# A change to a kernel

A Trainium2 kernel in raw Bass. Each change is traced through the code before it is run; then its result is given, and at the end why.

## The inputs

The reference program's inputs, by name, type and shape:

~~~text
x: float32 [3750, 256]
src: int32 [120000]
dst: int32 [120000]
edge_type_8: int32 [120000]
L0_gnn_conv_weights: float32 [8, 4, 256, 64]
L0_gnn_attn_l: float32 [8, 4, 64]
L0_gnn_attn_r: float32 [8, 4, 64]
L0_gnn_h_bias: float32 [256]
L0_mix_w_qkv: float32 [256, 1536]
L0_mix_w_out: float32 [512, 256]
L0_mix_b_out: float32 [256]
L0_ffn_attention_mask: float32 [8, 1, 1, 512]
L0_ffn_wr: float32 [256, 1]
L0_ffn_br: float32 [1]
L0_ffn_w1: float32 [256, 1024]
L0_ffn_b1: float32 [1024]
L0_ffn_w2: float32 [1024, 256]
L0_ffn_b2: float32 [256]
~~~

## The kernel

This version passes the check below. Parts that the changes do not touch are left out, as marked.

~~~python
import concourse.bass as bass
from concourse import mybir
from contextlib import ExitStack
NODES, DIM = 3750, 256
P = 128
NODE_TILES = -(-NODES // P)
NODES_PAD = NODE_TILES * P
RELS, HEADS, HEAD_DIM = 8, 4, 64
HEAD_COLS = HEAD_DIM + 1
ROW = HEADS * HEAD_COLS
EDGES = 120000
CHUNK_COLS = 15
SLOTS = 3
CHUNK_EDGES = P * CHUNK_COLS
CHUNKS = -(-EDGES // CHUNK_EDGES)
EDGES_PAD = CHUNKS * CHUNK_EDGES
CE = CHUNK_COLS * HEADS
MIX_HEADS, MIX_DIM = 8, 64
INNER = MIX_HEADS * MIX_DIM
HIDDEN = 4 * DIM
HID_TILES = HIDDEN // P
SELECTED = NODES // 2 - 1
GROUP_TILES = 3
GROUPS = NODE_TILES // GROUP_TILES
GROUP_TOKENS = GROUP_TILES * P
ITERS = CHUNKS // SLOTS
KV_ITERS = NODE_TILES // 2
MIX_ITERS = ITERS - KV_ITERS
MIX_TILES = NODE_TILES // MIX_ITERS
SEARCH_ROW = 336
SEARCH_ROWS = EDGES_PAD // SEARCH_ROW
PART_EDGES = EDGES_PAD // P
PIECE = 105
PIECES = PART_EDGES // PIECE
EPS = 1e-5
SLOPE = 0.2
BIG = 1e38
# ... lines 38 to 40 left out
def gps_layer(nc, a, out):
    f32, i32, bf16 = mybir.dt.float32, mybir.dt.int32, mybir.dt.bfloat16
    ALU, ACT, AX = mybir.AluOpType, mybir.ActivationFunctionType, mybir.AxisListType
    ds = bass.ds
    ctx = ExitStack()
    with ctx:
        def sb(name, shape, dt=f32, where=ctx):
            return where.enter_context(nc.sbuf_tensor(name, shape, dt))
        def sem(name):
            return ctx.enter_context(nc.semaphore(name))
        def dram(name, shape):
            return nc.dram_tensor(name, shape, f32, kind="Internal").ap()
# ... lines 53 to 68 left out
        ET = CHUNKS * CHUNK_COLS
# ... lines 70 to 80 left out
        psum = ctx.enter_context(nc.psum_tensor("psum", [P, 8, 512], f32))
        def tile_of(tensor, t):
            return tensor[:, ds(t, 1), :].rearrange("p o d -> p (o d)")
        def moments(dve, then, lo, hi, eps=EPS):
            b, t, u, m = bn[:, lo:hi], ln_t[:, lo:hi], ln_u[:, lo:hi], ln_mean[:, lo:hi]
            dve.tensor_tensor(t, b[:, :, 1], b[:, :, 4], ALU.subtract)
            dve.tensor_tensor(u, b[:, :, 2], b[:, :, 5], ALU.add)
            then(dve.tensor_tensor(m, b[:, :, 1], b[:, :, 4], ALU.add))
            dve.tensor_scalar(m, m, 0.5, None, ALU.mult)
            then(dve.tensor_tensor(t, t, t, ALU.mult))
            then(dve.tensor_scalar(u, u, 1.0 / DIM, eps, ALU.mult, ALU.add))
            then(dve.scalar_tensor_tensor(u, t, 0.25, u, ALU.mult, ALU.add))
        row_first_in, flat_in, edges_in, conv_in = (sem(n) for n in ("row_first_in", "flat_in", "edges_in", "conv_in"))
        attn_in = [sem("attn_l_in"), sem("attn_r_in")]
        x_in = [sem("x_in0"), sem("x_in1"), sem("x_in2")]
        const_ready, setup_done, std_ready = sem("const_ready"), sem("setup_done"), sem("std_ready")
        xn_ready, xt_psum, xt_ready = sem("xn_ready"), sem("xt_psum"), sem("xt_ready")
        logit_psum, logit_ready, logits_stored = sem("logit_psum"), sem("logit_ready"), sem("logits_stored")
        feat_psum, feat_ready = sem("feat_psum"), sem("feat_ready")
        store = [sem("store0"), sem("store1")]
        zeroed, rows_found = sem("zeroed"), [sem("rows_found0"), sem("rows_found1")]
        firsts_shifted, scattered, start_in = sem("firsts_shifted"), sem("scattered"), sem("start_in")
        piece_in, piece_done, piece_stored = [sem("piece_in0"), sem("piece_in1")], sem("piece_done"), [sem("piece_stored0"), sem("piece_stored1")]
        tile_seen, staged_seen = sem("tile_seen"), sem("staged_seen")
        HALF = NODE_TILES // 2
        LOGITS = RELS * HEADS
        LOGIT_TILES = 6
        X_PARTS = 3
        PART_TILES = NODE_TILES // X_PARTS
        marks = {}
        with ExitStack() as st:
# ... lines 112 to 116 left out
            xn = sb("xn", [P, LOGIT_TILES, DIM], f32, st)
            xt = sb("xt", [P, LOGIT_TILES, 2, P], f32, st)
            zeros = sb("zeros", [P, PART_EDGES // 3], f32, st)
            pieces = sb("pieces", [P, 3, PIECE * LOGITS], f32, st)
# ... lines 121 to 144 left out
            def _(dve):
                done = [0]
                def then(ins):
                    done[0] += 1
                    ins.then_inc(setup_done, 1)
                    dve.wait_ge(setup_done, done[0])
# ... lines 151 to 164 left out
                def search_rows(h):
                    ts = slice(h * HALF, (h + 1) * HALF)
                    then(dve.tensor_tensor(lower_row, row_first[:].unsqueeze(1).to_broadcast([P, HALF, SEARCH_ROWS]),
                                           node_id[:, ts].unsqueeze(2).to_broadcast([P, HALF, SEARCH_ROWS]), ALU.is_lt))
                    then(dve.tensor_reduce(row_of[:, ts], lower_row, AX.X, ALU.add))
                    then(dve.tensor_scalar(row_of[:, ts], row_of[:, ts], -1.0, 0.0, ALU.add, ALU.max))
                    then(dve.tensor_copy(row_idx[:, ts], row_of[:, ts]))
                    marks["rows %d" % h] = done[0]
# ... lines 173 to 217 left out
                then(dve.tensor_tensor(next_mask[:], dst, after, ALU.is_equal))
                def cols(tile):
                    return tile.rearrange("p (t c) -> p t c", c=CHUNK_COLS)
                for mask, open_, pass_, run, edge, far, order in (
                        (prev_mask, prev_open, prev_pass, first_run, 0, CHUNK_COLS - 1, 1),
# ... lines 223 to 239 left out
                for i in range(PIECES):
                    z = i % 2
                    piece = pieces[:, z].rearrange("p (e j) -> p e j", j=LOGITS)
                    picked = pieces[:, 2].rearrange("p (e j) -> p e j", j=LOGITS)
                    part = slice(i * PIECE, (i + 1) * PIECE)
                    dve.tensor_tensor(kind_is[:], kind_f[:, part].unsqueeze(2).to_broadcast([P, PIECE, RELS]),
                                      kind_no[:].unsqueeze(1).to_broadcast([P, PIECE, RELS]), ALU.is_equal)
                    dve.wait_ge(piece_in[z], 16 * (i // 2 + 1))
                    for j in range(LOGITS):
                        last = dve.tensor_tensor_scan(out=piece[:, :, j], data0=keep[:, part], data1=piece[:, :, j],
                                                      initial=carry[:, j:j + 1], op0=ALU.mult, op1=ALU.add)
                    then(last)
# ... lines 252 to 295 left out
            def _(pool):
                pool.memset(ident[:], 0.0).then_inc(const_ready, 1)
                for tile, pattern, step in ((iota_free, [[1, P]], 0), (block_base, [[P, NODE_TILES + 1]], 0),
                                            (node_id, [[P, NODE_TILES]], 1), (kind_no, [[1, RELS]], 0)):
                    pool.iota(tile[:], pattern=pattern, base=0, channel_multiplier=step,
                              allow_small_or_imprecise_dtypes=True).then_inc(const_ready, 1)
                pool.wait_ge(const_ready, 5)
                pool.affine_select(out=ident[:], in_=ident[:], compare_op=ALU.not_equal, fill=1.0, base=0,
                                   pattern=[[-1, P]], channel_multiplier=1).then_inc(const_ready, 2)
                def gather(out_, table_, idx, rows_, signal):
                    pool.indirect_dma_start(out=out_, out_offset=None, in_=table_,
                                            in_offset=bass.IndirectOffsetOnAxis(ap=idx, axis=0),
                                            bounds_check=rows_ - 1, oob_is_err=True).then_inc(signal, 16)
                for t in range(NODE_TILES):
                    if t % HALF == 0:
# ... lines 311 to 321 left out
            def _(act):
# ... lines 323 to 328 left out
                def norm(t, u):
                    act.wait_ge(xt_psum, t + 1)
                    nc.scalar.activation(xn[:, u], tile_of(x_res, t), ACT.Identity, bias=ln_shift[:, ds(t, 1)],
                                         scale=ln_rstd[:, ds(t, 1)]).then_inc(xn_ready, 1)
                def evacuate(n, u):
                    act.wait_ge(xt_psum, n + 1 + LOGIT_TILES)
                    nc.scalar.copy(xt[:, u], psum[:, u, 0:2 * P].rearrange("p (k n) -> p k n", k=2)).then_inc(xt_ready, 1)
                def logit_tiles(i, ahead=True):
                    for u in range(LOGIT_TILES):
                        evacuate(i * LOGIT_TILES + u, u)
                    for u in range(LOGIT_TILES if ahead else 0):
                        norm((i + 1) * LOGIT_TILES + u, u)
                    act.wait_ge(logit_psum, i + 1)
                    nc.scalar.copy(er_all[:, ds(i * LOGIT_TILES, LOGIT_TILES), :].rearrange("p t j -> p (t j)"),
                                   psum[:, 6, 0:LOGIT_TILES * LOGITS]).then_inc(logit_ready, 1)
                for u in range(LOGIT_TILES):
# ... lines 345 to 348 left out
                def norm2(t, u):
                    act.wait_ge(xt_psum, t + NODE_TILES + LOGIT_TILES - 1)
                    nc.scalar.activation(xn[:, u], tile_of(x_res, t), ACT.Identity, bias=ln_shift[:, ds(t, 1)],
                                         scale=ln_rstd[:, ds(t, 1)]).then_inc(xn_ready, 1)
                def tile(t, u, ahead):
                    if ahead:
                        norm2(t + 1, 1 - u)
                    act.wait_ge(store[u], (t // 2 if isinstance(t, int) else i_now[0]) * 16 + 16)
                    for r in range(RELS):
                        act.wait_ge(feat_psum, RELS * t + r + 1)
                        nc.scalar.copy(table[:, u, r], psum[:, 2 + r % 4, 0:ROW]).then_inc(feat_ready, 1)
                        if r == RELS // 2 and ahead:
                            evacuate(t + 1 + NODE_TILES, 1 - u)
                    act.wait_ge(feat_ready, RELS * t + RELS + 4)
                    act.dma_start(features.rearrange("(t n r) c -> t n (r c)", r=RELS, n=P)[ds(t, 1)].rearrange("o n c -> (o n) c"),
                                  table[:, u].rearrange("p r c -> p (r c)")).then_inc(store[u], 16)
# ... lines 365 to 367 left out
                with act.Fori(0, NODE_TILES // 2 - 1) as i:
                    i_now[0] = i
                    for u in range(2):
                        tile(i * 2 + u, u, True)
                tile(NODE_TILES - 2, 0, True)
                tile(NODE_TILES - 1, 1, False)
                for u in range(2):
                    act.wait_ge(store[u], 16 * (NODE_TILES // 2) + 16)
            @block.tensor
            def _(pe):
                pe.sem_inc(xt_psum, LOGIT_TILES)
                pe.wait_ge(const_ready, 7)
                pe.sem_inc(logit_ready, 1)
                def transposes(t, u):
                    pe.wait_ge(xn_ready, t + 1)
                    for k in range(2):
                        last = nc.tensor.transpose(psum[:, u, k * P:(k + 1) * P], xn[:, u, k * P:(k + 1) * P], ident[:])
                    last.then_inc(xt_psum, 1)
                pe.wait_ge(setup_done, marks["dst weights"])
                with pe.Fori(0, NODE_TILES // LOGIT_TILES) as i:
                    for u in range(LOGIT_TILES):
                        transposes(i * LOGIT_TILES + u, u)
                    pe.wait_ge(logit_ready, i + 1)
                    for u in range(LOGIT_TILES):
                        pe.wait_ge(xt_ready, i * LOGIT_TILES + u + 1)
                        for k in range(2):
                            last = nc.tensor.matmul(psum[:, 6, u * LOGITS:(u + 1) * LOGITS], xt[:, u, k], conv_er[:, k],
                                                    start=(k == 0), stop=(k == 1))
                    last.then_inc(logit_psum, 1)
                def tile(t, u, ahead):
                    pe.wait_ge(xt_ready, t + NODE_TILES + 1)
                    for r in range(RELS):
                        pe.wait_ge(feat_ready, RELS * t + r + 1)
                        for k in range(2):
                            last = nc.tensor.matmul(psum[:, 2 + r % 4, 0:ROW], xt[:, u, k],
                                                    conv[:, k, r * HEADS:(r + 1) * HEADS, :].rearrange("p h c -> p (h c)"),
                                                    start=(k == 0), stop=(k == 1))
                        last.then_inc(feat_psum, 1)
                        if r == RELS // 4 and ahead:
                            transposes(t + 1 + NODE_TILES, 1 - u)
                transposes(NODE_TILES, 0)
                pe.wait_ge(setup_done, marks["src weights"])
                with pe.Fori(0, NODE_TILES // 2 - 1) as i:
                    for u in range(2):
                        tile(i * 2 + u, u, True)
                tile(NODE_TILES - 2, 0, True)
                tile(NODE_TILES - 1, 1, False)
        PREP = 12
        gathered = [sem(f"gathered{u}") for u in range(SLOTS)]
        er_in = [sem(f"er_in{u}") for u in range(SLOTS)]
        idx_staged, chunk_free, chunk_done, prep, er_seen = (sem(n) for n in ("idx_staged", "chunk_free", "chunk_done", "prep", "er_seen"))
        decay_psum, masks_ready, masks_free, masks_psum, tails_psum, masks_copied, carries_psum, exp_ready = sem("decay_psum"), sem("masks_ready"), sem("masks_free"), sem("masks_psum"), sem("tails_psum"), sem("masks_copied"), sem("carries_psum"), sem("exp_ready")
        onehot_ready, sums_psum = sem("onehot_ready"), sem("sums_psum")
        first_step, extra_added = sem("first_step"), sem("extra_added")
        main_init, mixw_in, bias_in, centred = sem("main_init"), sem("mixw_in"), sem("bias_in"), sem("centred")
        xnb_ready, xtb_psum, xtb_ready, kv_psum = sem("xnb_ready"), sem("xtb_psum"), sem("xtb_ready"), sem("kv_psum")
        squares_ready, v_ready, var_ready, stdb_ready = sem("squares_ready"), sem("v_ready"), sem("var_ready"), sem("stdb_ready")
        rk_ready, k_ready, dots_psum, dots_added = sem("rk_ready"), sem("k_ready"), sem("dots_psum"), sem("dots_added")
        wq_psum, wq_ready, g_psum, g_ready, eff_psum, eff_ready = (sem(n) for n in ("wq_psum", "wq_ready", "g_psum", "g_ready", "eff_psum", "eff_ready"))
        dots_masked, mix_psum, mix_added = sem("dots_masked"), sem("mix_psum"), sem("mix_added")
        PAIRS = MIX_HEADS // 2
        TAILS, SMALL, SUMS, MORE, KEYS, VALUES = 0, 1, 2, 5, 6, 7
        with ExitStack() as st:
            rows = sb("rows", [P, SLOTS, CHUNK_COLS, ROW], f32, st)
            er = sb("er", [P, SLOTS, CHUNK_COLS, HEADS], f32, st)
            idx_now = sb("idx_now", [P, SLOTS, CHUNK_COLS], i32, st)
            onehot = sb("onehot", [P, SLOTS + 1, CHUNK_COLS, P], f32, st)
            e = sb("e", [P, CE], f32, st)
            lin = sb("lin", [P, CE], f32, st)
            mask_f = sb("mask_f", [P, SLOTS, CE], f32, st)
            mask_b = sb("mask_b", [P, SLOTS, CE], f32, st)
            max_f = sb("max_f", [P, CE], f32, st)
            max_b = sb("max_b", [P, CE], f32, st)
            seg_max = sb("seg_max", [P, CE], f32, st)
            reach_f = sb("reach_f", [P, CE], f32, st)
            reach_b = sb("reach_b", [P, CE], f32, st)
            pass_now = sb("pass_now", [P, SLOTS, 2, HEADS], f32, st)
            pass_t = sb("pass_t", [HEADS, 2 * P], f32, st)
            carry_f = sb("carry_f", [HEADS, SLOTS, P + 1], f32, st)
            carry_b = sb("carry_b", [HEADS, P + 1], f32, st)
            from_prev = sb("from_prev", [P, HEADS], f32, st)
            ones_row = sb("ones_row", [P, CE], f32, st)
            arg = sb("arg", [P, CE + HEADS], f32, st)
            ex = sb("ex", [P, CE + HEADS], f32, st)
            decay = sb("decay", [1, SLOTS, HEADS], f32, st)
            factor = sb("factor", [P, HEADS], f32, st)
            wqkv = sb("wqkv", [P, 2, 3 * INNER], f32, st)
            wout = sb("wout", [P, PAIRS, DIM], f32, st)
            bias = sb("bias", [1, 2, DIM], f32, st)
            bsum = sb("bsum", [1, DIM], f32, st)
            ones_b = sb("ones_b", [1, P], f32, st)
            hmean = sb("hmean", [P, 2, 2 * MIX_HEADS], f32, st)
            xn = sb("xnb", [P, 2, DIM], f32, st)
            xt = sb("xtb", [P, 2, 2, P], f32, st)
            kv_work = sb("kv_work", [P, 6, INNER], f32, st)
            squares, ks, vs = kv_work[:, 0:2], kv_work[:, 2:4], kv_work[:, 4:6]
            wqt = kv_work[:, 0:2].rearrange("p a n -> p (a n)").rearrange("p (a k n) -> p a k n", a=PAIRS, k=2)
            g = kv_work[:, 2:4].rearrange("p a n -> p (a n)").rearrange("p (a n) -> p a n", a=PAIRS)
# ... lines 466 to 472 left out
            def schedule(each):
                eng, body, between = each
                with eng.Fori(0, KV_ITERS) as i:
                    for u in range(SLOTS):
                        body(i * SLOTS + u, i, u, "kv", True)
                between()
                with eng.Fori(KV_ITERS, ITERS - 1) as i:
                    for u in range(SLOTS):
                        body(i * SLOTS + u, i, u, "mix", True)
                for u in range(SLOTS):
                    body((ITERS - 1) * SLOTS + u, ITERS - 1, u, "mix", u < SLOTS - 1)
            def mix_tiles(i, u):
                for j in range(2 * u, min(2 * u + 2, MIX_TILES)):
                    yield (i - KV_ITERS) * MIX_TILES + j, j % 2
            @block.sync
            def _(sp):
                sp.dma_start(wqkv[:], a["wqkv"].rearrange("(k p) n -> p k n", p=P)).then_inc(mixw_in, 16)
                sp.dma_start(wout[:], a["wout"].rearrange("(k p) n -> p k n", p=P)).then_inc(mixw_in, 16)
                sp.dma_start(bias[:, 0], a["h_bias"].rearrange("(o n) -> o n", o=1)).then_inc(bias_in, 16)
# ... lines 492 to 501 left out
            def _(pool):
                pool.sem_inc(chunk_free, SLOTS)
                with pool.Fori(0, ITERS) as i:
                    for u in range(SLOTS):
# ... lines 506 to 510 left out
                        for c in range(CHUNK_COLS):
                            pool.indirect_dma_start(out=rows[:, u, c], out_offset=None, in_=features,
                                                    in_offset=bass.IndirectOffsetOnAxis(ap=idx_now[:, u, c:c + 1], axis=0),
                                                    bounds_check=NODES_PAD * RELS - 1, oob_is_err=True).then_inc(gathered[u], 16)
            def hc(tile, n=CE):
                return tile[:, 0:n].rearrange("p (h c) -> p h c", h=HEADS)
            def by_head(edge_data, t):
                return edge_data[:, ds(t * CHUNK_COLS, CHUNK_COLS)].unsqueeze(1).to_broadcast([P, HEADS, CHUNK_COLS])
            @block.vector
            def _(dve):
# ... lines 521 to 532 left out
                dve.wait_ge(mixw_in, 32)
                wkv = [wqkv[:, k, INNER:3 * INNER].rearrange("p (h d) -> p h d", d=MIX_DIM) for k in range(2)]
                for k in range(2):
                    dve.tensor_reduce(hmean[:, k], wkv[k], AX.X, ALU.add).then_inc(centred, 1)
# ... lines 537 to 544 left out
                def after(t, n):
                    dve.wait_ge(prep, PREP * t + n)
# ... lines 547 to 560 left out
                def across(t, u):
                    dve.wait_ge(tails_psum, t + 1)
                    dve.tensor_tensor_scan(out=carry_f[:, u, 1:P + 1], data0=pass_t[:, 0:P], data1=psum[0:HEADS, TAILS, 0:P],
                                           initial=carry_f[:, u, 0:1], op0=ALU.add, op1=ALU.max)
                    dve.tensor_tensor_scan(out=carry_b[:, 0:P][:, ::-1], data0=pass_t[:, P:2 * P][:, ::-1],
                                           data1=psum[0:HEADS, TAILS, P:2 * P][:, ::-1],
                                           initial=-BIG, op0=ALU.add, op1=ALU.max).then_inc(prep, 1)
# ... lines 568 to 589 left out
                def blocks(t, u):
                    for j in range(0 if u == 0 else 2, 3):
                        first_of[u + j] = dve.value_load(last_block[P - 1:P, ds(t + j, 1)], min_val=0, max_val=NODE_TILES - 1)
                    return first_of[u], first_of[u + 1], first_of[u + 2]
                def one_hot(z, t, b):
                    dve.scalar_tensor_tensor(onehot[:, z], iota_free[:].unsqueeze(1).to_broadcast([P, CHUNK_COLS, P]),
                                             block_base[:, ds(b, 1)],
                                             dst_f[:, ds(t * CHUNK_COLS, CHUNK_COLS)].unsqueeze(2).to_broadcast([P, CHUNK_COLS, P]),
                                             ALU.add, ALU.is_equal).then_inc(onehot_ready, 1)
                def block_sums(b):
                    return acc[:, ds(b, 1)].rearrange("p o h c -> p (o h) c")
                def get_factor(t):
                    dve.wait_ge(first_step, 2 * t + 1)
                    dve.wait_ge(decay_psum, t + 1)
                    dve.tensor_scalar(factor[:], psum[:, SMALL, 16:16 + HEADS], 1.0, None, ALU.add).then_inc(first_step, 1)
                def add_first(t, u, b):
                    dve.wait_ge(sums_psum, t + b + 1)
                    dve.wait_ge(first_step, 2 * t + 2)
                    dve.wait_ge(extra_added, b + 1)
                    sums = block_sums(b)
                    for h in range(HEADS):
                        last = dve.scalar_tensor_tensor(sums[:, h, :], sums[:, h, :], factor[:, h:h + 1],
                                                        psum[:, SUMS + u, h * HEAD_COLS:(h + 1) * HEAD_COLS], ALU.mult, ALU.add)
                    last.then_inc(first_step, 1)
                def add_last(t, first, last):
                    with dve.If(first < last):
                        dve.wait_ge(sums_psum, t + last + 1)
                        dve.tensor_tensor(block_sums(last), block_sums(last),
                                          psum[:, MORE, 0:ROW].rearrange("p (h c) -> p h c", h=HEADS), ALU.add).then_inc(extra_added, 1)
                def kv_variance(k, z):
                    dve.wait_ge(squares_ready, 2 * k + 2)
                    dve.tensor_reduce(kv_var[:], squares.rearrange("p a (h d) -> p (a h) d", d=MIX_DIM), AX.X,
                                      ALU.add).then_inc(var_ready, 1)
                    dve.wait_ge(var_ready, 3 * k + 1)
                    dve.tensor_scalar(kv_var[:], kv_var[:], 1.0 / MIX_DIM, EPS, ALU.mult, ALU.add).then_inc(var_ready, 1)
                    dve.wait_ge(var_ready, 3 * k + 2)
                    dve.tensor_tensor(kv_prod[:], kv_var[:, 0:MIX_HEADS], kv_var[:, MIX_HEADS:], ALU.mult).then_inc(var_ready, 1)
                def kv_scale(k, z):
                    dve.wait_ge(stdb_ready, k + 1)
                    dve.reciprocal(rk[:], rk[:]).then_inc(rk_ready, 1)
                    dve.wait_ge(rk_ready, k + 1)
                    keys = ks[:, z].rearrange("p (h d) -> p h d", d=MIX_DIM)
                    dve.tensor_tensor(keys, keys, rk[:].unsqueeze(2).to_broadcast([P, MIX_HEADS, MIX_DIM]), ALU.mult).then_inc(k_ready, 1)
                def kv_add(n):
                    dve.wait_ge(dots_psum, n + 1)
                    flat_dots = dots[:].rearrange("p a b -> p (a b)")
                    dve.tensor_tensor(flat_dots, flat_dots, psum[:, TAILS, :], ALU.add).then_inc(dots_added, 1)
# ... lines 637 to 639 left out
                numerators(0, 0)
                def body(t, i, u, phase, more):
                    before, first, last = blocks(t, u)
                    k = i * 2 + u - 1
# ... lines 644 to 656 left out
                    if more:
                        one_hot((u + 1) % SLOTS, t + 1, last)
                        with dve.If(last < first + 2):
                            across(t + 1, (u + 1) % SLOTS)
                    if phase == "kv" and u:
                        kv_variance(k, u - 1)
                    if more:
# ... lines 664 to 667 left out
                    dve.sem_inc(chunk_done, 1)
                    if phase == "kv" and u:
                        kv_scale(k, u - 1)
                    if phase == "kv" and u != 1:
                        kv_add(i * 2 + u // 2)
                def between():
                    kv_add(NODE_TILES)
                    dve.wait_ge(dots_added, NODE_TILES + 2)
                    for lo in (0, MIX_DIM):
                        dve.tensor_scalar(dots_diag[lo:lo + MIX_DIM, :, lo:lo + MIX_DIM], dots[lo:lo + MIX_DIM, :, lo:lo + MIX_DIM],
                                          1.0 / NODES, None, ALU.mult).then_inc(dots_masked, 1)
                    dve.wait_ge(g_psum, 1)
                    dve.tensor_copy(g.rearrange("p a b -> p (a b)").rearrange("p (a b) -> p a b", a=2), psum[:, KEYS:KEYS + 2, :]).then_inc(g_ready, 1)
                    dve.wait_ge(eff_psum, 1)
                    dve.tensor_copy(eff[:].rearrange("p a b -> p (a b)"), psum[:, TAILS, :]).then_inc(eff_ready, 1)
                def mixed_body(t, i, u, phase, more):
                    body(t, i, u, phase, more)
                    if phase == "mix":
                        pair = list(mix_tiles(i, u))
                        dve.wait_ge(mix_psum, pair[-1][0] + 1)
                        for n, z in pair:
                            dve.tensor_tensor(tile_of(x_res, n), tile_of(x_res, n), psum[:, VALUES, z * DIM:(z + 1) * DIM],
                                              ALU.add).then_inc(mix_added, 1)
                schedule((dve, mixed_body, between))
                add_last(CHUNKS - 1, first_of[SLOTS], first_of[SLOTS + 1])
            @block.scalar
            def _(act):
                def norm(n, t, z):
                    act.wait_ge(xtb_psum, n + 1)
                    nc.scalar.activation(xn[:, z], tile_of(x_res, t), ACT.Identity, bias=ln_shift[:, ds(t, 1)],
                                         scale=ln_rstd[:, ds(t, 1)]).then_inc(xnb_ready, 1)
                def evacuate(n, through, z, bank, at):
                    act.wait_ge(xtb_psum, through + 2)
                    nc.scalar.copy(xt[:, z], psum[:, bank, at:at + 2 * P].rearrange("p (k n) -> p k n", k=2)).then_inc(xtb_ready, 1)
                def masks(t, u):
                    nc.scalar.copy(hc(mask_f[:, u]), by_head(prev_mask, t))
                    nc.scalar.copy(hc(mask_b[:, u]), by_head(next_mask, t))
                    nc.scalar.copy(pass_now[:, u, 0], prev_pass[:, ds(t, 1)].to_broadcast([P, HEADS]))
                    nc.scalar.copy(pass_now[:, u, 1], next_pass[:, ds(t, 1)].to_broadcast([P, HEADS])).then_inc(masks_ready, 1)
                def open_masks(t):
                    act.wait_ge(masks_psum, t + 1)
                    nc.scalar.copy(pass_t[:], psum[0:HEADS, TAILS, 2 * P:4 * P]).then_inc(masks_copied, 1)
                def exponentials(t, u):
                    act.wait_ge(prep, PREP * t + 2)
                    act.sem_inc(masks_free, 1)
                    nc.scalar.copy(rows[:, u, :, HEAD_DIM::HEAD_COLS], ones_row[:].rearrange("p (c h) -> p c h", h=HEADS))
                    act.wait_ge(prep, PREP * t + 10)
                    nc.scalar.activation(ex[:], arg[:], ACT.Exp).then_inc(exp_ready, 1)
                act.wait_ge(main_init, 8)
                masks(0, 0)
                open_masks(0)
                masks(1, 1)
                exponentials(0, 0)
                def body(t, i, u, phase, more):
                    k = i * 2 + u
                    ahead = more and (u < SLOTS - 2 or not isinstance(t, int))
                    pair = [(n + NODE_TILES, n, z) for n, z in mix_tiles(i, u)] if phase == "mix" else []
                    if phase == "kv" and u < 2:
                        norm(k, k, u)
                    for n, tile, z in pair:
                        norm(n, tile, z)
                    if more:
                        open_masks(t + 1)
                    if phase == "kv" and u < 2:
                        evacuate(k, k + 1, u, VALUES, 0)
                    for n, tile, z in pair:
                        evacuate(n, pair[-1][0] + 1, z, KEYS, z * DIM)
                    if more:
                        exponentials(t + 1, (u + 1) % SLOTS)
                    if ahead:
                        masks(t + 2, (u + 2) % SLOTS)
                    if phase == "kv" and u:
                        act.wait_ge(var_ready, 3 * (k - 1) + 3)
                        nc.scalar.activation(rk[:], kv_prod[:], ACT.Sqrt).then_inc(stdb_ready, 1)
                    if phase == "kv" and u < 2:
                        act.wait_ge(kv_psum, k + 1)
                        for j in range(2):
                            nc.scalar.activation(squares[:, j], psum[:, KEYS + j, :], ACT.Square).then_inc(squares_ready, 1)
                        nc.scalar.copy(ks[:, u], psum[:, KEYS, :])
                        nc.scalar.copy(vs[:, u], psum[:, VALUES, :]).then_inc(v_ready, 1)
                def between():
                    act.wait_ge(wq_psum, 1)
                    nc.scalar.copy(wqt.rearrange("p a k n -> p (a k n)").rearrange("p (b n) -> p b n", b=2),
                                   psum[:, KEYS:KEYS + 2, :]).then_inc(wq_ready, 1)
                schedule((act, body, between))
            @block.tensor
            def _(pe):
                pe.sem_inc(xtb_psum, 2)
                pe.sem_inc(mix_added, 1)
                pe.sem_inc(chunk_done, 1)
                pe.sem_inc(v_ready, 1)
                pe.sem_inc(k_ready, 1)
                pe.wait_ge(main_init, 8)
                def mask_tails(t, u):
                    pe.wait_ge(masks_ready, t + 1)
                    for j in range(2):
                        last = nc.tensor.matmul(psum[0:HEADS, TAILS, (2 + j) * P:(3 + j) * P], pass_now[:, u, j], ident[:], start=True, stop=True)
                    last.then_inc(masks_psum, 1)
                def tails(t):
                    pe.wait_ge(prep, PREP * t + 4)
                    pe.wait_ge(masks_copied, t + 1)
                    for j, tile in enumerate((hc(max_f)[:, :, CHUNK_COLS - 1], hc(max_b)[:, :, 0])):
                        last = nc.tensor.matmul(psum[0:HEADS, TAILS, j * P:(j + 1) * P], tile, ident[:], start=True, stop=True)
                    last.then_inc(tails_psum, 1)
                def carries(t, u):
                    pe.wait_ge(prep, PREP * t + 6)
                    nc.tensor.matmul(psum[:, SMALL, 0:HEADS], carry_f[:, u, 0:P], ident[0:HEADS, 0:HEADS], start=True, stop=True)
                    nc.tensor.matmul(psum[:, SMALL, HEADS:2 * HEADS], carry_b[:, 1:P + 1], ident[0:HEADS, 0:HEADS],
                                     start=True, stop=True).then_inc(carries_psum, 1)
                def products(n, z):
                    pe.wait_ge(v_ready, n + 1)
                    pe.wait_ge(k_ready, n + 1)
                    for j in range(PAIRS):
                        last = nc.tensor.matmul(psum[:, TAILS, j * P:(j + 1) * P], vs[:, z, j * P:(j + 1) * P],
                                                ks[:, z, j * P:(j + 1) * P], start=True, stop=True)
                    last.then_inc(dots_psum, 1)
                def step(t, u, b, z, bank, between=lambda c: None):
                    pe.wait_ge(onehot_ready, t + b + 1)
                    if z < SLOTS:
                        pe.wait_ge(prep, PREP * t + PREP)
                    for c in range(CHUNK_COLS):
                        last = nc.tensor.matmul(psum[:, bank, 0:ROW], onehot[:, z, c], rows[:, u, c],
                                                start=(c == 0), stop=(c == CHUNK_COLS - 1))
                        between(c)
                    last.then_inc(sums_psum, 1)
                first_of = {}
                mask_tails(0, 0)
                tails(0)
                carries(0, 0)
                pe.wait_ge(centred, 6)
                def transposes(n, z, bank, at):
                    pe.wait_ge(xnb_ready, n + 1)
                    for j in range(2):
                        last = nc.tensor.transpose(psum[:, bank, at + j * P:at + (j + 1) * P], xn[:, z, j * P:(j + 1) * P], ident[:])
                    last.then_inc(xtb_psum, 1)
                def body(t, i, u, phase, more):
                    if u == 0:
                        first_of[0] = pe.value_load(last_block[P - 1:P, ds(t + 1, 1)], min_val=0, max_val=NODE_TILES - 1)
                    first_of[u + 1] = pe.value_load(last_block[P - 1:P, ds(t + 2, 1)], min_val=0, max_val=NODE_TILES - 1)
                    first, last_b = first_of[u], first_of[u + 1]
                    k = i * 2 + u
                    pair = list(mix_tiles(i, u)) if phase == "mix" else []
                    def mix():
                        if pair:
                            pe.wait_ge(mix_added, pair[0][0] + 1)
                        for n, z in pair:
                            pe.wait_ge(xtb_ready, n + NODE_TILES + 1)
                            nc.tensor.matmul(psum[:, VALUES, z * DIM:(z + 1) * DIM], ones_b[:], bsum[:], start=True, stop=False)
                            for half in range(2):
                                last = nc.tensor.matmul(psum[:, VALUES, z * DIM:(z + 1) * DIM], xt[:, z, half], eff[:, half],
                                                        start=False, stop=(half == 1))
                            last.then_inc(mix_psum, 1)
                    def between_products(c):
                        if c == 7:
                            pe.wait_ge(chunk_done, t + 1)
                            nc.tensor.matmul(psum[:, SMALL, 16:16 + HEADS], onehot[0:1, u, 0, :], decay[:, u],
                                             start=True, stop=True).then_inc(decay_psum, 1)
                        if more and c == 0:
                            if phase == "kv" and u != 2:
                                pe.wait_ge(dots_added, i * 2 + u + 1)
                            mask_tails(t + 1, (u + 1) % SLOTS)
                        if more and c == 3:
                            tails(t + 1)
                        if c == 5 and phase == "kv" and u < 2:
                            transposes(k, u, VALUES, 0)
                        if c == 5:
                            for n, z in pair:
                                transposes(n + NODE_TILES, z, KEYS, z * DIM)
                        if more and c == 8:
                            carries(t + 1, (u + 1) % SLOTS)
                        if c == CHUNK_COLS - 4 and phase == "kv" and u != 1:
                            products(i * 2 + u // 2, 1 - u // 2)
                        if c == CHUNK_COLS - 2:
                            mix()
                    step(t, u, first, u, SUMS + u, between_products)
                    with pe.If(first < last_b):
                        with pe.Fori(first + 1, last_b + 1) as b:
                            step(t, u, b, SLOTS, MORE)
                    pe.wait_ge(sums_psum, t + last_b + 1)
                    pe.sem_inc(chunk_free, 1)
                    if phase == "kv" and u < 2:
                        pe.wait_ge(xtb_ready, k + 1)
                        for j in range(2):
                            for half in range(2):
                                last = nc.tensor.matmul(psum[:, KEYS + j, :], xt[:, u, half], wqkv[:, half, (1 + j) * INNER:(2 + j) * INNER],
                                                        start=(half == 0), stop=(half == 1))
                        last.then_inc(kv_psum, 1)
                def between():
                    pe.wait_ge(dots_added, NODE_TILES + 1)
                    products(NODE_TILES, 1)
                    for j in range(PAIRS):
                        for half in range(2):
                            n = (2 * j + half) * P
                            last = nc.tensor.transpose(psum[:, KEYS + n // 512, n % 512:n % 512 + P], wqkv[:, half, j * P:(j + 1) * P], ident[:])
                    last.then_inc(wq_psum, 1)
                    pe.wait_ge(dots_masked, 2)
                    pe.wait_ge(wq_ready, 1)
                    for j in range(PAIRS):
                        n = j * DIM
                        last = nc.tensor.matmul(psum[:, KEYS + n // 512, n % 512:n % 512 + DIM], dots_diag[:, j], wout[:, j], start=True, stop=True)
                    last.then_inc(g_psum, 1)
                    pe.wait_ge(g_ready, 1)
                    for half in range(2):
                        for j in range(PAIRS):
                            last = nc.tensor.matmul(psum[:, TAILS, half * DIM:(half + 1) * DIM], wqt[:, j, half], g[:, j],
                                                    start=(j == 0), stop=(j == PAIRS - 1))
                    last.then_inc(eff_psum, 1)
                    pe.wait_ge(eff_ready, 1)
                schedule((pe, body, between))
        tail_step, ln2_std, wts_in, small_in = sem("tail_step"), sem("ln2_std"), sem("wts_in"), sem("small_in")
        wt_psum, wt_ready, w_stored, w_row_in = sem("wt_psum"), sem("wt_ready"), sem("w_stored"), sem("w_row_in")
        xf_staged, xf_psum, xf_ready = sem("xf_staged"), sem("xf_psum"), sem("xf_ready")
        h_psum, h_ready, y_psum, y_ready, ones_ready = (sem(n) for n in ("h_psum", "h_ready", "y_psum", "y_ready", "ones_ready"))
        out_ready, out_stored = sem("out_ready"), sem("out_stored")
        LN_PARTS = ((0, GROUP_TILES), (GROUP_TILES, 3 * GROUP_TILES), (3 * GROUP_TILES, NODE_TILES))
        OUT_TILES = 5
        with ExitStack() as st:
            w1 = sb("w1", [P, 2, HIDDEN], f32, st)
            w2 = sb("w2", [P, HID_TILES, DIM], f32, st)
            b1 = sb("b1", [P, HID_TILES], f32, st)
            wr = sb("wr", [P, DIM], f32, st)
            br = sb("br", [P, 1], f32, st)
            b2 = sb("b2", [1, DIM], f32, st)
# ... lines 891 to 910 left out
            def _(dve):
                done = [0]
                def then(ins):
                    done[0] += 1
                    ins.then_inc(tail_step, 1)
                    dve.wait_ge(tail_step, done[0])
                x_heads = flat_x.rearrange("p (t d) -> p t d", d=HEAD_DIM)
                then(dve.tensor_scalar(rden[:], heads[:, :, HEAD_DIM], 1e-30, None, ALU.max))
                then(dve.reciprocal(rden[:], rden[:]))
                for part, (lo, hi) in enumerate(LN_PARTS):
                    hs = slice(lo * HEADS, hi * HEADS)
                    then(dve.tensor_tensor(heads[:, hs, 0:HEAD_DIM], heads[:, hs, 0:HEAD_DIM],
# ... lines 923 to 930 left out
                    moments(dve, then, lo, hi)
                    marks["variance %d" % part] = done[0]
                    dve.wait_ge(ln2_std, part + 1)
                    then(dve.reciprocal(ln_rstd[:, lo:hi], ln_rstd[:, lo:hi]))
                    with dve.Fori(lo // GROUP_TILES, hi // GROUP_TILES) as i:
# ... lines 936 to 939 left out
                    done[0] += hi - lo
                    marks["xn %d" % part] = done[0]
                    dve.wait_ge(tail_step, done[0])
                dve.wait_ge(small_in, 64)
# ... lines 944 to 996 left out
            def _(pool):
                pool.memset(ones[:], 1.0).then_inc(ones_ready, 1)
                pool.memset(lower[:], 1.0).then_inc(ones_ready, 1)
                pool.wait_ge(ones_ready, 2)
                pool.affine_select(out=lower[:], in_=lower[:], compare_op=ALU.is_gt, fill=0.0, base=0,
                                   pattern=[[-1, P]], channel_multiplier=1).then_inc(ones_ready, 1)
            @block.scalar
            def _(act):
                def root(part):
                    lo, hi = LN_PARTS[part]
                    act.wait_ge(tail_step, marks["variance %d" % part])
                    nc.scalar.activation(ln_rstd[:, lo:hi], ln_u[:, lo:hi], ACT.Sqrt).then_inc(ln2_std, 1)
                def stage(g):
                    for j in range(GROUP_TILES):
                        act.wait_ge(xf_psum, GROUP_TILES * g + j + 1)
                        nc.scalar.copy(xf[:, j], tile_of(xn2, g * GROUP_TILES + j)).then_inc(xf_staged, 1)
                def evacuate(g):
                    for j in range(GROUP_TILES):
                        act.wait_ge(xf_psum, GROUP_TILES * g + j + 1 + GROUP_TILES)
                        nc.scalar.copy(xft[:, :, j * P:(j + 1) * P], psum[:, j % 2, 0:2 * P].rearrange("p (k n) -> p k n", k=2)).then_inc(xf_ready, 1)
                def group(g, more=True, part=None):
                    for c in range(HID_TILES):
                        if c == HID_TILES // 2 and part is not None:
                            root(part)
                            act.wait_ge(tail_step, marks["xn %d" % part])
                        if c == HID_TILES // 2 and more:
                            stage(g + 1)
                        act.wait_ge(h_psum, HID_TILES * g + c + 1)
# ... lines 1025 to 1028 left out
                    for j in range(GROUP_TILES):
                        act.wait_ge(y_psum, GROUP_TILES * g + j + 1)
                        nc.scalar.copy(tile_of(y_all, g * GROUP_TILES + j), psum[:, 4 + j % 2, 0:DIM]).then_inc(y_ready, 1)
                root(0)
                act.wait_ge(tail_step, marks["xn 0"])
                stage(0)
                evacuate(0)
                act.wait_ge(small_in, 64)
                group(0, part=1)
                group(1)
                group(2, part=2)
                act.wait_ge(wt_psum, 1)
                nc.scalar.copy(weight_t[:], psum[0:NODE_TILES, 7, 0:P]).then_inc(wt_ready, 1)
                with act.Fori(3, GROUPS - 1) as g:
                    group(g)
                group(GROUPS - 1, False)
            @block.tensor
            def _(pe):
                pe.sem_inc(xf_psum, GROUP_TILES)
                def transposes(g):
                    for j in range(GROUP_TILES):
                        pe.wait_ge(xf_staged, GROUP_TILES * g + j + 1)
                        if j == 2:
                            pe.wait_ge(xf_ready, GROUP_TILES * g + 1)
                        for k in range(2):
                            last = nc.tensor.transpose(psum[:, j % 2, k * P:(k + 1) * P], xf[:, j, k * P:(k + 1) * P], ident[:])
                        last.then_inc(xf_psum, 1)
                def group(g, more=True):
                    pe.wait_ge(xf_ready, GROUP_TILES * g + GROUP_TILES)
                    for c in range(HID_TILES):
                        if c >= 2:
                            pe.wait_ge(h_ready, HID_TILES * g + c - 1)
                        for k in range(2):
                            last = nc.tensor.matmul(psum[:, 2 + c % 2, 0:GROUP_TOKENS], w1[:, k, c * P:(c + 1) * P], xft[:, k],
                                                    start=(k == 0), stop=(k == 1))
                        last.then_inc(h_psum, 1)
# ... lines 1065 to 1067 left out
                    for j in range(GROUP_TILES):
                        if j == 2:
                            pe.wait_ge(y_ready, GROUP_TILES * g + 1)
                        nc.tensor.matmul(psum[:, 4 + j % 2, 0:DIM], ones[:], b2[:], start=True, stop=False)
                        for c in range(HID_TILES):
                            last = nc.tensor.matmul(psum[:, 4 + j % 2, 0:DIM], hid[:, c, j * P:(j + 1) * P], w2[:, c],
                                                    start=False, stop=(c == HID_TILES - 1))
                        last.then_inc(y_psum, 1)
# ... lines 1076 to 1081 left out
                pe.wait_ge(tail_step, marks["weight"])
                nc.tensor.matmul(psum[0:NODE_TILES, 7, 0:P], weight[:], ident[:], start=True, stop=True).then_inc(wt_psum, 1)
                with pe.Fori(3, GROUPS - 1) as g:
                    group(g)
                group(GROUPS - 1, False)
def kernel(x, src, dst, edge_type_8, L0_gnn_conv_weights, L0_gnn_attn_l, L0_gnn_attn_r, L0_gnn_h_bias,
# ... lines 1088 to 1092 left out
    def chunks(values, fill):
        padded = np.full(EDGES_PAD, fill, values.dtype)
        padded[:EDGES] = values
        return padded
    def lay(padded):
        return padded.reshape(CHUNKS, P, CHUNK_COLS).transpose(1, 0, 2).reshape(P, -1)
    src, dst, kind = (np.asarray(v) for v in (src, dst, edge_type_8))
    dst_pad = chunks(dst, NODES_PAD - 1)
    before = np.concatenate([np.full(1, -1, dst.dtype), dst_pad[:-1]])
    after = np.concatenate([dst_pad[1:], np.full(1, -1, dst.dtype)])
# ... lines 1103 to 1105 left out
    arrays = {
# ... lines 1107 to 1113 left out
        "h_bias": np.asarray(L0_gnn_h_bias), "b_out": np.asarray(L0_mix_b_out),
        "wqkv": np.asarray(L0_mix_w_qkv), "wout": np.asarray(L0_mix_w_out),
        "wr": np.asarray(L0_ffn_wr).reshape(DIM), "br": np.asarray(L0_ffn_br),
        "w1": np.asarray(L0_ffn_w1), "w2": np.asarray(L0_ffn_w2),
# ... lines 1118 to 1121 left out
    aps = {k[3:]: nc.dram_tensor(k, v.shape, mybir.dt.from_np(v.dtype), kind="ExternalInput").ap() for k, v in arrays.items()}
    out = nc.dram_tensor("out", (NODES, DIM), mybir.dt.float32, kind="ExternalOutput").ap()
# ... lines 1124 to 1127 left out
~~~

## The check

Each version is built for the chip and then run in the instruction-level simulator with its race detector on. The run must end, and the outputs must be finite and agree with the reference within bounds. A version can fail by a data race, a semaphore race, a deadlock, NaN or inf, wrong values, a read of memory that it has not written, or a refusal by the build. The simulator fills memory that was never written with NaN and refuses most reads of bytes that still belong to an earlier tile.

## Change 1, to the kernel above

~~~diff
--- before.py
+++ after.py
@@ -420,7 +420,7 @@
         onehot_ready, sums_psum = sem("onehot_ready"), sem("sums_psum")
         first_step, extra_added = sem("first_step"), sem("extra_added")
         main_init, mixw_in, bias_in, centred = sem("main_init"), sem("mixw_in"), sem("bias_in"), sem("centred")
-        xnb_ready, xtb_psum, xtb_ready, kv_psum = sem("xnb_ready"), sem("xtb_psum"), sem("xtb_ready"), sem("kv_psum")
+        xnb_ready, xtb_psum, xtb_ready, keys_psum, values_psum = sem("xnb_ready"), sem("xtb_psum"), sem("xtb_ready"), sem("keys_psum"), sem("values_psum")
         squares_ready, v_ready, var_ready, stdb_ready = sem("squares_ready"), sem("v_ready"), sem("var_ready"), sem("stdb_ready")
         rk_ready, k_ready, dots_psum, dots_added = sem("rk_ready"), sem("k_ready"), sem("dots_psum"), sem("dots_added")
         wq_psum, wq_ready, g_psum, g_ready, eff_psum, eff_ready = (sem(n) for n in ("wq_psum", "wq_ready", "g_psum", "g_ready", "eff_psum", "eff_ready"))
@@ -730,6 +730,12 @@
                         open_masks(t + 1)
                     if phase == "kv" and u < 2:
                         evacuate(k, k + 1, u, VALUES, 0)
+                        act.wait_ge(keys_psum, k + 1)
+                        nc.scalar.copy(ks[:, u], psum[:, KEYS, :])
+                    if phase == "kv" and u:
+                        act.wait_ge(v_ready, k + 1)
+                        for j, tile in enumerate((ks, vs)):
+                            nc.scalar.activation(squares[:, j], tile[:, u - 1], ACT.Square).then_inc(squares_ready, 1)
                     for n, tile, z in pair:
                         evacuate(n, pair[-1][0] + 1, z, KEYS, z * DIM)
                     if more:
@@ -740,10 +746,7 @@
                         act.wait_ge(var_ready, 3 * (k - 1) + 3)
                         nc.scalar.activation(rk[:], kv_prod[:], ACT.Sqrt).then_inc(stdb_ready, 1)
                     if phase == "kv" and u < 2:
-                        act.wait_ge(kv_psum, k + 1)
-                        for j in range(2):
-                            nc.scalar.activation(squares[:, j], psum[:, KEYS + j, :], ACT.Square).then_inc(squares_ready, 1)
-                        nc.scalar.copy(ks[:, u], psum[:, KEYS, :])
+                        act.wait_ge(values_psum, k + 1)
                         nc.scalar.copy(vs[:, u], psum[:, VALUES, :]).then_inc(v_ready, 1)
                 def between():
                     act.wait_ge(wq_psum, 1)
@@ -817,6 +820,11 @@
                                 last = nc.tensor.matmul(psum[:, VALUES, z * DIM:(z + 1) * DIM], xt[:, z, half], eff[:, half],
                                                         start=False, stop=(half == 1))
                             last.then_inc(mix_psum, 1)
+                    def project(z, part, bank, signal):
+                        for half in range(2):
+                            last = nc.tensor.matmul(psum[:, bank, :], xt[:, z, half], wqkv[:, half, part * INNER:(part + 1) * INNER],
+                                                    start=(half == 0), stop=(half == 1))
+                        last.then_inc(signal, 1)
                     def between_products(c):
                         if c == 7:
                             pe.wait_ge(chunk_done, t + 1)
@@ -828,8 +836,11 @@
                             mask_tails(t + 1, (u + 1) % SLOTS)
                         if more and c == 3:
                             tails(t + 1)
-                        if c == 5 and phase == "kv" and u < 2:
+                        if c == 0 and phase == "kv" and u < 2:
                             transposes(k, u, VALUES, 0)
+                        if c == 2 and phase == "kv" and u < 2:
+                            pe.wait_ge(xtb_ready, k + 1)
+                            project(u, 1, KEYS, keys_psum)
                         if c == 5:
                             for n, z in pair:
                                 transposes(n + NODE_TILES, z, KEYS, z * DIM)
@@ -846,12 +857,7 @@
                     pe.wait_ge(sums_psum, t + last_b + 1)
                     pe.sem_inc(chunk_free, 1)
                     if phase == "kv" and u < 2:
-                        pe.wait_ge(xtb_ready, k + 1)
-                        for j in range(2):
-                            for half in range(2):
-                                last = nc.tensor.matmul(psum[:, KEYS + j, :], xt[:, u, half], wqkv[:, half, (1 + j) * INNER:(2 + j) * INNER],
-                                                        start=(half == 0), stop=(half == 1))
-                        last.then_inc(kv_psum, 1)
+                        project(u, 2, VALUES, values_psum)
                 def between():
                     pe.wait_ge(dots_added, NODE_TILES + 1)
                     products(NODE_TILES, 1)
~~~

### Trace

1. The hunks in order.
 - Semaphores: `kv_psum` is replaced by `keys_psum` and `values_psum`.
 - ScalarE, early part of the kv body: after `evacuate`, a wait on `keys_psum` and the copy of bank KEYS (6) to `ks[:, u]`. For u = 1, 2 there is a wait on `v_ready` and two Square activations from `ks[:, u - 1]` and `vs[:, u - 1]` into `squares`.
 - ScalarE, late part: the squares from PSUM and the `ks` copy are gone; the `vs` copy waits on `values_psum`.
 - TensorE: a helper `project(z, part, bank, signal)`.
 - TensorE: `transposes(k, u, VALUES, 0)` moves from c == 5 to c == 0; the keys projection runs at c == 2 behind `xtb_ready`.
 - TensorE, end of step: only the values projection into bank VALUES (7) remains, with no wait of its own.

2. Operands. `project` with part 1 covers wqkv columns 512:1024 and part 2 covers 1024:1536, the same as `(1 + j) * INNER`. Each output is 512 fp32, one bank, with start on half 0. The Square activations now read SBUF fp32 [P, 512] and write SBUF fp32, which ScalarE may do. One more semaphore, for the roughly one hundred named here, remains below the 256 on the core, of which some are reserved. No buffer grows.

3. Does the transpose at c == 0 get its input? It waits `xnb_ready >= k + 1`. ScalarE's `norm(k, k, u)` opens the same body and waits `xtb_psum >= k + 1`. With `sem_inc(xtb_psum, 2)`, k = 0 and 1 go at once; k = 2 needs 3, that is, transposes 0 done, which is the last reader of `xn[:, 0]`. ScalarE reaches that norm after its previous body, whose last wait is `values_psum`, raised by TensorE at the end of the previous chunk. No wait points forward here.

4. Bank 7. Transposes k overwrite it at c == 0. Its last reader is the `vs` copy of k - 1, which precedes `norm(k)` on ScalarE's FIFO queue; `xnb_ready` therefore covers it. `evacuate(k, k + 1, ...)` waits `k + 3`, which is 2 plus transposes 0..k. Then `project(u, 2, VALUES, ...)` overwrites the bank. Its own `xtb_ready` wait was removed, but TensorE passed `pe.wait_ge(xtb_ready, k + 1)` at c == 2 of the same chunk, so the evacuation read is finished. Nothing else of the kv phase on TensorE uses bank 7 between.

5. Bank 6. The keys projection k overwrites what the `ks` copy of k - 1 read. That copy precedes `evacuate(k)` on ScalarE, and the projection waits for evacuate k. The projection sits inside the open SUMS + u accumulation, but in another bank, so its `first_mm` clear does not reach that group; the Trainium skill's PSUM page limits the zero region to the one bank written.

6. Reuse of `xt[:, u]`. It is read at c == 2 and again after the step. The next write to that slot is evacuate k + 2, which waits for transposes k + 2. Those come after the values projection k in TensorE order, and the Trainium skill's TensorE page states that MATMULs start and complete in program order. The slot is safe.

7. `ks[:, u]` is now overwritten much earlier, in mid-step. Can products still be reading it? `products(i * 2 + u // 2, 1 - u // 2)` reads slot 1 at u = 0, c = 11, and slot 0 at u = 2, c = 11. Slot 1 is rewritten in chunk u = 1 after `keys_psum`, a later TensorE instruction than the u = 0 products. Slot 0 is rewritten at u = 0 of the next trip, after the u = 2 products. The in-place scale is also ordered: for i = 3, products(6) waits `k_ready >= 7`, the pre-increment plus scales 0..5, so slot 1's last scale (k = 5) is done; products(7) needs 8 and covers scale 6 on slot 0.

8. Do the squares see complete, unscaled data? At u = 1, i = 0, k = 1: `v_ready >= 2` is the pre-increment 1 plus the `vs` copy of tile 0. At u = 2, k = 2: `v_ready >= 3`, tiles 0 and 1. At i = 14: 30 and 31. The `ks` copy of the same tile stands before that `vs` copy on the same strict-FIFO engine. VectorE scales slot u - 1 in `kv_scale`, behind `stdb_ready`, which the Sqrt raises after `var_ready`, itself after `squares_ready`. The squares therefore precede the scaling of their slot.

9. Squares count and reuse. `kv_variance(k, u - 1)` has k = 2i + u - 1 and waits `2 * k + 2`. At i = 0, u = 1 that is 2; u = 2 gives 4; at i = 14, 58 and 60. Two increments per tile match. Can the u = 2 squares overwrite a pending reduce? At u = 1 ScalarE passes `act.wait_ge(var_ready, 3 * (k - 1) + 3)`, which is 3 at i = 0, so the reduce of tile 0 is over. The wait at u = 2 covers the next trip in the same way.

10. Is there a cycle? In chunk t ScalarE goes: norm, `open_masks(t + 1)`, evacuate, keys copy, squares, `exponentials(t + 1)`. TensorE at c == 0 runs `mask_tails(t + 1)` before the transposes, so `open_masks` proceeds; c == 2 needs only evacuate; c == 3 `tails` needs `masks_copied`, already issued. VectorE runs `across` (after c == 3), then waits the squares, which need c == 2 at most. The `prep` count that `exponentials` waits for is not needed by the squares, which precede it. Thus VectorE's later wait on `ex` and ScalarE's wait on `var_ready` after the exponentials both point backwards. At c == 0 the `dots_added` wait for u = 1 is 2i + 2, met by `kv_add(2i)` at the end of VectorE's u = 0 body, whose products came at c == 11 of that earlier chunk. No cycle forms. Part of VectorE's body is left out, but the printed order of `kv_variance` against `across` is enough.

11. Edges of the phase. The wqkv centring is waited once by `pe.wait_ge(centred, 6)` before the first body, so the earlier keys projection is covered. The first `products(0, 1)` reads slot 1 before any tile writes it, at the same point as formerly; the lines that could initialise it are left out, and the first `ks` write is still behind `main_init`. In `between`, products(30) waits `v_ready >= 31`, which implies both bank reads of tile 29 are finished before the weight transposes reuse banks 6 and 7. The `wqt` write into the squares region follows ScalarE's final `var_ready` wait of 90.

12. Forecast. The riskiest new access is the early overwrite of `ks[:, u]` in mid-chunk; it closes through `act.wait_ge(keys_psum, k + 1)`, whose increment stands after the slot's last products on TensorE. The removed `xtb_ready` wait is covered at c == 2. Arithmetic is the same fp32 data read from a copy. The version is expected to pass.

Verdict before the run: it passes the check (chance of passing: 88 in 100).

### Result

The version passed the check.

## Why change 1 passed

A near version failed with a data race:

~~~text
RaceCondition: Single-core race (core 0)
READ(kv_work) without proper synchronization with prior op WRITE(kv_work) which is Activation instruction #432, but this READ is only synchronized with Activation instructions through #430.
Prior Instruction I-3991 : ACT TensorCopy wait:S[values_psum]>=R[Activation_tmp_3927] out=[dt.float32@kv_work_set+2560:[[3072, 128], [1, 512]]] in=[dt.float32@psum_set+3584:[[4096, 128], [1, 512]]]  update:S[v_ready]++1
Current Instruction I-3997 : ACT Activation out=[dt.float32@kv_work_set+512:[[3072, 128], [1, 512]]] in=[dt.float32@kv_work_set+2560:[[3072, 128], [1, 512]], 0, 1, 0] func=ActivationFunctionType.Square  update:S[squares_ready]++1
~~~

From that version to this one:

~~~diff
--- before.py
+++ after.py
@@ -734,4 +734,5 @@
                         nc.scalar.copy(ks[:, u], psum[:, KEYS, :])
                     if phase == "kv" and u:
+                        act.wait_ge(v_ready, k + 1)
                         for j, tile in enumerate((ks, vs)):
                             nc.scalar.activation(squares[:, j], tile[:, u - 1], ACT.Square).then_inc(squares_ready, 1)
~~~

The change makes ScalarE square `ks` and `vs` from SBUF, where earlier it squared PSUM banks. The second activation now reads what ScalarE's own `nc.scalar.copy(vs[:, u], psum[:, VALUES, :]).then_inc(v_ready, 1)` wrote, so a same-engine read-after-write exists that the old kernel did not have. `act.wait_ge(v_ready, k + 1)` orders it: 3 at i = 0, u = 2, the pre-increment plus two copies. The `ks` copy of a tile precedes its `vs` copy on the same queue.

The near version lacked just that wait. Its message names the pair: the `vs` copy I-3991, writing `kv_work` at +2560, and Square I-3997, reading +2560 and writing +512. In 512-element slots these are `vs[:, 1]` and `squares[:, 1]`, hence u = 2. That body skips the `u < 2` block and its `keys_psum` wait, so ScalarE is synchronized with itself only through #430, while the copy is #432.

The rule comes from the message: queue order does not cover a dependent read. The Trainium skill's VectorE page agrees, reporting stale same-engine reads on trn2 without a semaphore, a ScalarE accumulator output used as the next op's scale among them. A Square after a copy on the chip is not run.

The trace in hindsight. Step 8 decided it: `v_ready` counts 2 and 3 at i = 0, and 30 and 31 at i = 14, recount correctly. Step 12 ranked the `ks` overwrite as riskiest, yet the near version broke at the `vs` read that step 8 closed.

Step 3 is false in "its previous body, whose last wait is `values_psum`": for u = 0 the previous body is u = 2, whose last wait is `act.wait_ge(var_ready, 3 * (k - 1) + 3)`. No cycle follows.

Step 10's `dots_added` count needs one increment from left-out lines: `kv_add(2i)` brings 2i + 1, and the wait asks for 2i + 2. Step 11 leaves the first contents of slot 1 to left-out lines. For the simulator the pass settles both.

To carry over. When an engine's read moves from PSUM to an SBUF copy that the same engine wrote, look for a wait that covers that copy, or an explicit drain, on every path to the read, including trips that skip other waits.
